# Reworked start of the two-convolution kernel: PE warm-up and filler matmuls, per-half weight preparation, earlier group-0 visits, and a new load order for the first two images

A Trainium2 kernel in raw Bass, reviewed for correctness before it was run.

## The reference

~~~python
import numpy as np
import jax
import jax.numpy as jnp
def _softmax(x, axis=-1):
    return jax.nn.softmax(x, axis=axis)
def _gelu(x):
    return jax.nn.gelu(x, approximate=True)
def _silu(x):
    return jax.nn.silu(x)
def _sigmoid(x):
    return jax.nn.sigmoid(x)
def _layernorm(x, axis=-1, eps=1e-05):
    m = jnp.mean(x, axis=axis, keepdims=True)
    v = jnp.var(x, axis=axis, keepdims=True)
    return (x - m) / jnp.sqrt(v + eps)
def _scatter_add(tgt, idx, src, axis=0):
    return tgt.at[idx].add(src)
def _segment_sum(src, seg, n):
    return jax.ops.segment_sum(src, seg, n)
kernel_name = 'mk_conv_seq_d1_conv_nchw256_r4_849ad8'
def setup_inputs(seed: int=0):
    np.random.seed(seed)
    _w = jnp.asarray
    def _rec_inputs():
        import jax
        import jax.numpy as jnp
        _gk = jax.random.key(seed)
        x = -0.0003957 + 1 * jax.random.normal(jax.random.fold_in(_gk, 1), (16, 64, 56, 56), jnp.float32)
        return x
    x = _rec_inputs()
    def _L0_conv_setup():
        import jax, jax.numpy as jnp
        import numpy as np
        EPS = 1e-05
        CG_GROUPS = 4
        CG_ALPHA = 2.0
        def conv3x3(x, w, stride=1):
            return jax.lax.conv_general_dilated(x, w, window_strides=(stride, stride), padding=((1, 1), (1, 1)), dimension_numbers=('NCHW', 'OIHW', 'NCHW'))
        def qconv_cg(x, w, theta):
            cin = x.shape[1]
            base = cin // CG_GROUPS
            yp = conv3x3(x[:, :base], w[:, :base])
            yr = conv3x3(x[:, base:], w[:, base:])
            d = jax.nn.sigmoid(CG_ALPHA * (yp - theta[None, :, None, None]))
            return yp + d * yr
        def bn(x, gamma, beta, mean, var):
            inv = gamma * jax.lax.rsqrt(var + EPS)
            return x * inv[None, :, None, None] + (beta - mean * inv)[None, :, None, None]
        key = jax.random.key(seed)
        k0, k1, k2 = jax.random.split(key, 3)
        C = 64
        x = jax.random.normal(k0, (16, C, 56, 56), jnp.float32)
        scale = 1.0 / np.sqrt(C * 9)
        w_a = jax.random.normal(k1, (C, C, 3, 3), jnp.float32) * scale
        w_b = jax.random.normal(k2, (C, C, 3, 3), jnp.float32) * scale
        z = jnp.zeros((C,), jnp.float32)
        o = jnp.ones((C,), jnp.float32)
        return dict(x=x, w_a=w_a, theta_a=z, gamma_a=o, beta_a=z, mean_a=z, var_a=o, w_b=w_b, theta_b=z, gamma_b=o, beta_b=z, mean_b=z, var_b=o)
    _L0_conv_all = _L0_conv_setup()
    _L0_conv_in = {k: v for k, v in _L0_conv_all.items() if k in ('w_a', 'theta_a', 'gamma_a', 'beta_a', 'mean_a', 'var_a', 'w_b', 'theta_b', 'gamma_b', 'beta_b', 'mean_b', 'var_b')}
    del _L0_conv_all
    return {'x': x, 'L0_conv_w_a': _L0_conv_in['w_a'], 'L0_conv_theta_a': _L0_conv_in['theta_a'], 'L0_conv_gamma_a': _L0_conv_in['gamma_a'], 'L0_conv_beta_a': _L0_conv_in['beta_a'], 'L0_conv_mean_a': _L0_conv_in['mean_a'], 'L0_conv_var_a': _L0_conv_in['var_a'], 'L0_conv_w_b': _L0_conv_in['w_b'], 'L0_conv_theta_b': _L0_conv_in['theta_b'], 'L0_conv_gamma_b': _L0_conv_in['gamma_b'], 'L0_conv_beta_b': _L0_conv_in['beta_b'], 'L0_conv_mean_b': _L0_conv_in['mean_b'], 'L0_conv_var_b': _L0_conv_in['var_b']}
def reference(x, L0_conv_w_a, L0_conv_theta_a, L0_conv_gamma_a, L0_conv_beta_a, L0_conv_mean_a, L0_conv_var_a, L0_conv_w_b, L0_conv_theta_b, L0_conv_gamma_b, L0_conv_beta_b, L0_conv_mean_b, L0_conv_var_b):
    import jax
    import jax.numpy as jnp
    def _L0_conv_ref(x, w_a, theta_a, gamma_a, beta_a, mean_a, var_a, w_b, theta_b, gamma_b, beta_b, mean_b, var_b):
        import jax, jax.numpy as jnp
        import numpy as np
        EPS = 1e-05
        CG_GROUPS = 4
        CG_ALPHA = 2.0
        def conv3x3(x, w, stride=1):
            return jax.lax.conv_general_dilated(x, w, window_strides=(stride, stride), padding=((1, 1), (1, 1)), dimension_numbers=('NCHW', 'OIHW', 'NCHW'))
        def qconv_cg(x, w, theta):
            cin = x.shape[1]
            base = cin // CG_GROUPS
            yp = conv3x3(x[:, :base], w[:, :base])
            yr = conv3x3(x[:, base:], w[:, base:])
            d = jax.nn.sigmoid(CG_ALPHA * (yp - theta[None, :, None, None]))
            return yp + d * yr
        def bn(x, gamma, beta, mean, var):
            inv = gamma * jax.lax.rsqrt(var + EPS)
            return x * inv[None, :, None, None] + (beta - mean * inv)[None, :, None, None]
        h = jax.nn.relu(bn(qconv_cg(x, w_a, theta_a), gamma_a, beta_a, mean_a, var_a))
        h = bn(qconv_cg(h, w_b, theta_b), gamma_b, beta_b, mean_b, var_b)
        return jax.nn.relu(x + h)
    def _gn(v, G=32, eps=1e-05):
        B_, C_, H_, W_ = v.shape
        g = v.reshape(B_, G, C_ // G, H_, W_)
        m = jnp.mean(g, axis=(2, 3, 4), keepdims=True)
        s = jnp.var(g, axis=(2, 3, 4), keepdims=True)
        return ((g - m) / jnp.sqrt(s + eps)).reshape(v.shape)
    def _ln_c(v, eps=1e-06):
        m = jnp.mean(v, axis=1, keepdims=True)
        s = jnp.var(v, axis=1, keepdims=True)
        return (v - m) / jnp.sqrt(s + eps)
    def _ln_t(v, eps=1e-05):
        m = jnp.mean(v, axis=-1, keepdims=True)
        s = jnp.var(v, axis=-1, keepdims=True)
        return (v - m) / jnp.sqrt(s + eps)
    def _to_tokens(v):
        B_, C_, H_, W_ = v.shape
        return v.reshape(B_, C_, H_ * W_).transpose(0, 2, 1)
    def _from_tokens(t, like):
        B_, C_, H_, W_ = like.shape
        return t.transpose(0, 2, 1).reshape(B_, C_, H_, W_)
    x = _L0_conv_ref(x, L0_conv_w_a, L0_conv_theta_a, L0_conv_gamma_a, L0_conv_beta_a, L0_conv_mean_a, L0_conv_var_a, L0_conv_w_b, L0_conv_theta_b, L0_conv_gamma_b, L0_conv_beta_b, L0_conv_mean_b, L0_conv_var_b)
    return x
_drawn_inputs = setup_inputs
def setup_inputs(seed=0):
    import zlib
    import numpy as np
    out = dict(_drawn_inputs(seed))
    spreads = {'L0_conv_theta_a': (0.0, 0.428),
     'L0_conv_gamma_a': (1.0, 0.2),
     'L0_conv_beta_a': (0.0, 0.1),
     'L0_conv_mean_a': (0.0, 0.1),
     'L0_conv_var_a': (1.0, 0.2),
     'L0_conv_theta_b': (0.0, 0.352),
     'L0_conv_gamma_b': (1.0, 0.2),
     'L0_conv_beta_b': (0.0, 0.1),
     'L0_conv_mean_b': (0.0, 0.1),
     'L0_conv_var_b': (1.0, 0.2)}
    factors = {}
    for name, (base, spread) in spreads.items():
        noise = np.random.default_rng([zlib.crc32(name.encode()), seed]).standard_normal(out[name].shape)
        drawn = base * np.exp(spread * noise) if base else spread * noise
        out[name] = jnp.asarray(drawn.astype(out[name].dtype))
    for name, factor in factors.items():
        out[name] = (out[name] * factor).astype(out[name].dtype)
    return out
~~~

## The kernel before

This version passed the check below.

~~~python
from contextlib import ExitStack
import concourse.bass as bass
from concourse import mybir
ALU = mybir.AluOpType
ACT = mybir.ActivationFunctionType
F32 = mybir.dt.float32
F32R = mybir.dt.float32r
P = 128
EPS = 1e-5
ALPHA = 2.0
GROUPS = 4
TAPS = 3
BANK = 512
GR = 16
ROWS = 2 * GR
BLK, BLK_B = 8, 9
YR_BANKS, YP_BANKS = 5, 3
ROUND = 4
TURNS = ((0, 1, 2, 3), (0, 3, 2, 1), (1, 0, 3, 2), (2, 1, 0, 3))
OFFSET = (20, 0, 6, 12)
FIRST_GROUP = (1, 2, 3, 1)
LAST_GROUP = (3, 1, 2, 3)
XH_IMGS, X_IMGS, H_IMGS, OUT_IMGS, MIX = 4, 6, 4, 2, 4
MARGIN = 8
AHEAD, SOON = 6, 4
def gated_conv_pair_kernel(nc, x, w_a, theta_a, gamma_a, beta_a, mean_a, var_a,
                           w_b, theta_b, gamma_b, beta_b, mean_b, var_b, out):
    B, C, H, W = x.shape
    assert C == GROUPS * GR and GROUPS * ROWS == P and B % 2 == 0
    SLOTS = H // 2
    XS = SLOTS + 1
    PITCH = W + 1
    HALF = BLK // 2
    HRING = H_IMGS * XS
    assert BLK_B * PITCH - 1 <= BANK and SLOTS == 3 * BLK + HALF and B % H_IMGS == 0
    A_PAIR = 7
    NA = B // 2 * A_PAIR
    b_blocks = [(ring * HRING + t, min(BLK_B, HRING - t))
                for ring in range(B // H_IMGS) for t in range(0, HRING, BLK_B)]
    NB = len(b_blocks)
    assert all(k >= BLK for t, k in b_blocks)
    def a_slots(n):
        pair, r = divmod(n, A_PAIR)
        if r == A_PAIR - 1:
            return [(2 * pair, 3 * BLK, HALF), (2 * pair + 1, 3 * BLK, HALF)]
        return [(2 * pair + r // 3, r % 3 * BLK, BLK)]
    def a_of(img, slot):
        return img // 2 * A_PAIR + (A_PAIR - 1 if slot >= 3 * BLK else img % 2 * 3 + slot // BLK)
    def a_needed(m):
        t, k = b_blocks[m]
        places = [divmod(t, XS) for t in range(t, t + k + 1) if t < B * XS]
        return max(a_of(img, s - 1) for img, s in places if s) + 1
    def b_pieces(m):
        t, n = b_blocks[m]
        col, cut = 0, []
        while n:
            k = min(n, X_IMGS * XS - t % (X_IMGS * XS), OUT_IMGS * XS - t % (OUT_IMGS * XS))
            cut.append((col, t, k))
            col, t, n = col + k * W, t + k, n - k
        return cut
    def b_done(img, slot=XS):
        return sum(t < XS * img + slot for t, k in b_blocks)
    order, place = [], {}
    for n in range(NA + NB):
        na = sum(kind == "a" for kind, m in order)
        nb = len(order) - na
        ready = nb < NB and na >= a_needed(nb) and place["a", a_needed(nb) - 1] + MARGIN <= n
        blk = ("b", nb) if na == NA or ready and order[-1][0] == "a" else ("a", na)
        place[blk] = n
        order.append(blk)
    TOTAL = len(order)
    assert TOTAL % ROUND == 0
    def visits(g, b):
        return b // ROUND * ROUND + TURNS[g].index(b % ROUND) + 1
    def group_before(g, b):
        if g in (0, FIRST_GROUP[b % ROUND]):
            return None
        return g - 1 if g > 1 else GROUPS - 1
    def slots_of(blk):
        kind, n = blk
        return b_blocks[n][1] if kind == "b" else BLK
    def leading(blk):
        return 0 if slots_of(blk) == BLK_B else 1
    CHUNKS = ((0, BLK + 1), (BLK + 1, 2 * BLK + 1), (2 * BLK + 1, XS))
    def chunk_of(n):
        pair, r = divmod(n, A_PAIR)
        return None if r == A_PAIR - 1 else (2 * pair + r // 3, r % 3)
    def chunks_needed(n):
        pair, r = divmod(n, A_PAIR)
        return 6 * pair + min(r + 1, 6)
    with ExitStack() as ctx:
        def sb(name, shape, dt=F32):
            return ctx.enter_context(nc.sbuf_tensor(name, shape, dt))
        def sem(name):
            return ctx.enter_context(nc.semaphore(name))
        x32 = sb("x32", [P, X_IMGS * XS, W])
        x_hi = sb("x_hi", [P, XH_IMGS, 1 + XS * PITCH + 1], F32R)
        x_lo = sb("x_lo", [P, XH_IMGS, 1 + XS * PITCH + 1], F32R)
        h_hi = sb("h_hi", [P, 1 + (HRING + 1) * PITCH + 1], F32R)
        h_lo = sb("h_lo", [P, 1 + (HRING + 1) * PITCH + 1], F32R)
        mix = sb("mix", [P, MIX, BLK_B * W])
        rows_out = sb("rows_out", [P, OUT_IMGS * XS, W])
        w_nat = [sb(f"w_nat{k}", [C, C, TAPS, TAPS]) for k in range(2)]
        w_pad = [sb(f"w_pad{k}", [C, TAPS + 1, TAPS, C, 2]) for k in range(2)]
        w_hi = [sb(f"w_hi{k}", [P, 2 * TAPS, P], F32R) for k in range(2)]
        w_lo = [sb(f"w_lo{k}", [P, 2 * TAPS, P], F32R) for k in range(2)]
        ident = sb("ident", [C, C])
        prm_rows = sb("prm_rows", [10, C])
        prm_dup = sb("prm_dup", [10, C, 2])
        prm = sb("prm", [P, 2, 5])
        veps = sb("veps", [P, 2])
        rvar = sb("rvar", [P, 2])
        rstd0 = sb("rstd0", [P, 2])
        sq = sb("sq", [P, 2])
        corr = sb("corr", [P, 2])
        rstd = sb("rstd", [P, 2])
        inv = sb("inv", [P, 2])
        mi = sb("mi", [P, 2])
        shift = sb("shift", [P, 2])
        gate_bias = sb("gate_bias", [P, 2])
        psum_flat = ctx.enter_context(nc.psum_tensor("acc", [P, 8 * BANK], F32))
        psum = psum_flat[:].rearrange("p (b n) -> p b n", n=BANK)
        w_landed = [sem(f"w_landed{c}") for c in "ab"]
        prm_landed = sem("prm_landed")
        ident_ready = sem("ident_ready")
        wpad_ready = sem("wpad_ready")
        wpad_odd_ready = sem("wpad_odd_ready")
        wt_ready = sem("wt_ready")
        whi_ready = sem("whi_ready")
        wlo_ready = sem("wlo_ready")
        prmdup_ready = sem("prmdup_ready")
        prmT_ready = sem("prmT_ready")
        rvar_ready = sem("rvar_ready")
        rstd0_ready = sem("rstd0_ready")
        prm_chain = sem("prm_chain")
        consts_ready = sem("consts_ready")
        xpads_zero = sem("xpads_zero")
        xcols_zero = sem("xcols_zero")
        hpads_zero = sem("hpads_zero")
        x_first = sem("x_first")
        x_landed = [sem(f"x_landed{n}") for n in range(X_IMGS)]
        xhi_ready = sem("xhi_ready")
        xlo_ready = sem("xlo_ready")
        visit_done = [sem(f"visit_done{g}") for g in range(GROUPS)]
        gate_ready = sem("gate_ready")
        gated_ready = sem("gated_ready")
        mixed_ready = sem("mixed_ready")
        h_ready = sem("h_ready")
        hhi_ready = sem("hhi_ready")
        hlo_ready = sem("hlo_ready")
        resid_ready = sem("resid_ready")
        out_ready = sem("out_ready")
        out_stored = [sem(f"out_stored{n}") for n in range(OUT_IMGS)]
        def slots(tile, t, k):
            return tile[:, 1 + t * PITCH:1 + (t + k) * PITCH].rearrange("p (s w) -> p s w", w=PITCH)
        def rows_of(bank, blk):
            first, k = bank * BANK, slots_of(blk)
            if leading(blk):
                at = psum_flat[:, first:first + k * PITCH]
            elif bank:
                at = psum_flat[:, first - 1:first - 1 + k * PITCH]
            else:
                return psum_flat[:, 0:k * PITCH].rearrange("p (s w) -> p s w", w=PITCH)[:, :, :W]
            return at.rearrange("p (s w) -> p s w", w=PITCH)[:, :, 1:]
        def yr_rows(b):
            return rows_of(b % YR_BANKS, order[b])
        def yp_rows(b):
            return rows_of(YR_BANKS + b % YP_BANKS, order[b])
        def mixed(b):
            return mix[:, b % MIX, 0:slots_of(order[b]) * W]
        def mix_rows(b):
            return mixed(b).rearrange("p (s w) -> p s w", w=W)
        def in_middle(tile, n):
            parts = a_slots(n)
            img, s, k = parts[0]
            t = (img % H_IMGS) * XS + 1 + s
            if len(parts) == 1:
                return slots(tile, t, k)[:, :, 1:1 + W]
            pair = slots(tile, (img % H_IMGS) * XS, 2 * XS).rearrange("p (i s) w -> p i s w", i=2)
            return pair[:, :, 1 + s:1 + s + k, 1:1 + W]
        def as_block(tile, n):
            if len(a_slots(n)) == 1:
                return tile.rearrange("p (s w) -> p s w", w=W)
            return tile.rearrange("p (i s w) -> p i s w", i=2, w=W)
        def x_chunk(img, c):
            s0, s1 = CHUNKS[c]
            t = (img % X_IMGS) * XS
            return x32[:, t + s0:t + s1, :]
        def split_chunk(tile, img, c):
            s0, s1 = CHUNKS[c]
            return slots(tile[:, img % XH_IMGS], s0, s1 - s0)[:, :, 1:1 + W]
        block = ctx.enter_context(nc.Block())
        x_rows = x.rearrange("b c (s q) w -> b q c s w", q=2)
        out_rows = out.rearrange("b c (s q) w -> b q c s w", q=2)
        def rows_at(tile, slot0, dram, img, q, s0, s1):
            if q == 0:
                lo, hi, back = max(s0, 1), s1, 1
            else:
                lo, hi, back = s0, min(s1, SLOTS), 0
            return tile[q:P:2, slot0 + lo:slot0 + hi, :], dram[img, 1 - q, :, lo - back:hi - back, :]
        def load_x(eng, img, s0, s1, done, parities=(0, 1)):
            for q in parities:
                to, src = rows_at(x32, (img % X_IMGS) * XS, x_rows, img, q, s0, s1)
                eng.dma_start(to, src).then_inc(done, 16)
        @block.sync
        def _(sp):
            def store(img, s0=0, s1=XS):
                sp.wait_ge(out_ready, b_done(img, s1))
                for q in range(2):
                    got, to = rows_at(rows_out, (img % OUT_IMGS) * XS, out_rows, img, q, s0, s1)
                    sp.dma_start(to, got).then_inc(out_stored[img % OUT_IMGS], 16)
            sp.dma_start(w_nat[0][:].rearrange("o i a b -> o (i a b)"),
                         w_a.rearrange("o i a b -> o (i a b)")).then_inc(w_landed[0], 16)
            sp.wait_ge(xpads_zero, 1)
            load_x(sp, 0, 0, BLK + 1, x_first, (0,))
            sp.dma_start(w_nat[1][:].rearrange("o i a b -> o (i a b)"),
                         w_b.rearrange("o i a b -> o (i a b)")).then_inc(w_landed[1], 16)
            load_x(sp, 0, BLK + 1, XS, x_landed[0])
            sp.wait_ge(xpads_zero, 2)
            for img in range(1, X_IMGS):
                load_x(sp, img, 0, XS, x_landed[img])
            for img in range(B):
                if img + X_IMGS < B:
                    sp.wait_ge(resid_ready, b_done(img))
                    load_x(sp, img + X_IMGS, 0, XS, x_landed[img % X_IMGS])
                if img < B - 1:
                    store(img)
            ends = [t + k - XS * (B - 1) for t, k in b_blocks[-4:]]
            for s0, s1 in zip([0] + ends, ends):
                store(B - 1, s0, s1)
            sp.wait_ge(out_stored[0], 32 * (B // OUT_IMGS))
            sp.wait_ge(out_stored[1], 32 * (B // OUT_IMGS + len(ends) - 1))
        @block.gpsimd
        def _(pool):
            nc.gpsimd.memset(ident[:], 0.0).then_inc(ident_ready, 1)
            pool.wait_ge(ident_ready, 1)
            nc.gpsimd.affine_select(out=ident[:], in_=ident[:], compare_op=ALU.not_equal, fill=1.0,
                                    base=0, pattern=[[-1, C]], channel_multiplier=1
                                    ).then_inc(ident_ready, 1)
            rows = [theta_a, gamma_a, beta_a, mean_a, var_a, theta_b, gamma_b, beta_b, mean_b, var_b]
            for n, v in enumerate(rows):
                pool.dma_start(prm_rows[n:n + 1, :], v.rearrange("(a c) -> a c", a=1)
                               ).then_inc(prm_landed, 16)
            for n, t in enumerate((h_hi, h_lo)):
                nc.gpsimd.memset(t[:, 0:1].bitcast(F32), 0.0)
                nc.gpsimd.memset(t[:, 1::PITCH].bitcast(F32), 0.0).then_inc(hpads_zero, 1)
                pool.wait_ge(hpads_zero, 2 * n + 1)
                nc.gpsimd.memset(slots(t, 0, HRING + 1)[:, 0:HRING + 1:XS, :].bitcast(F32), 0.0
                                 ).then_inc(hpads_zero, 1)
        @block.tensor
        def _(pe):
            def weights(k, bank):
                pe.wait_ge(wpad_ready, 3 * k + 3)
                pe.wait_ge(wpad_odd_ready, k + 1)
                for c in range(2):
                    for dx in range(TAPS):
                        tap = c * TAPS + dx
                        to = psum[:, bank + tap // 4, tap % 4 * P:(tap % 4 + 1) * P]
                        to = to.rearrange("p (c q) -> p q c", q=2)
                        for mq in range(2):
                            last = pe.transpose(
                                to[:, mq], w_pad[k][:, 2 * c - mq + 1, dx].rearrange("o i q -> o (i q)"),
                                ident[:])
                last.then_inc(wt_ready, 1)
            pe.wait_ge(ident_ready, 2)
            weights(0, 6)
            def moving(blk, part, c, dx, g):
                kind, n = blk
                rows = slice(g * ROWS, (g + 1) * ROWS)
                back = 1 - leading(blk)
                if kind == "a":
                    tile = (x_hi, x_lo)[part]
                    parts = a_slots(n)
                    img, s, k = parts[0]
                    at = back + (s + c) * PITCH + dx
                    if len(parts) == 1:
                        return tile[rows, img % XH_IMGS, at:at + k * PITCH]
                    return tile[rows, img % XH_IMGS:img % XH_IMGS + 2, at:at + k * PITCH]
                t, k = b_blocks[n]
                at = back + (t % HRING + c) * PITCH + dx
                return (h_hi, h_lo)[part][rows, at:at + k * PITCH - back]
            def sums(bank, blk):
                kind, n = blk
                to = psum[:, bank, 0:slots_of(blk) * PITCH - 1 + leading(blk)]
                if kind == "a" and len(a_slots(n)) == 2:
                    return to.rearrange("p (i w) -> p i w", i=2)
                return to
            UNITS = 2 * TAPS * 3
            def unit(g, b, u):
                kind, n = blk = order[b]
                k = 0 if kind == "a" else 1
                kind3, tap = divmod(u, 2 * TAPS)
                part, w = ((0, w_hi[k]), (0, w_lo[k]), (1, w_hi[k]))[kind3]
                c, dx = divmod(tap, TAPS)
                bank = YR_BANKS + b % YP_BANKS if g == 0 else b % YR_BANKS
                alone = g == 0
                return pe.matmul(sums(bank, blk), w[g * ROWS:(g + 1) * ROWS, tap],
                                 moving(blk, part, c, dx, g),
                                 start=(u == 0 and (alone or g == FIRST_GROUP[b % ROUND])),
                                 stop=(u == UNITS - 1 and (alone or g == LAST_GROUP[b % ROUND])))
            for step in range(UNITS * TOTAL + max(OFFSET)):
                if step == 13:
                    pe.wait_ge(wlo_ready, 2)
                    weights(1, 6)
                if step == 16:
                    pe.wait_ge(prmdup_ready, 2)
                    pe.transpose(psum[:, 5, 0:10], prm_dup[:].rearrange("n c q -> n (c q)"),
                                 ident[0:10, 0:10]).then_inc(prmT_ready, 1)
                for g in (1, 2, 3, 0):
                    if not 0 <= step - OFFSET[g] < UNITS * TOTAL:
                        continue
                    visit, u = divmod(step - OFFSET[g], UNITS)
                    b = visit // ROUND * ROUND + TURNS[g][visit % ROUND]
                    kind, n = order[b]
                    if u == 0 and g == FIRST_GROUP[b % ROUND]:
                        if kind == "a":
                            pe.wait_ge(xhi_ready, chunks_needed(n))
                            if n == 0:
                                pe.wait_ge(whi_ready, 1)
                        else:
                            pe.wait_ge(hhi_ready, a_needed(n))
                            if n == 0:
                                pe.wait_ge(hpads_zero, 4)
                        if b >= YR_BANKS:
                            pe.wait_ge(gated_ready, b - YR_BANKS + 1)
                    if b == 0 and g == 1 and u == 4:
                        pe.wait_ge(whi_ready, 2)
                    if b == 0 and g == 1 and u == 2 * TAPS:
                        pe.wait_ge(wlo_ready, 2)
                    if u == 4 * TAPS and g == FIRST_GROUP[b % ROUND]:
                        if kind == "a":
                            pe.wait_ge(xlo_ready, chunks_needed(n))
                        else:
                            pe.wait_ge(hlo_ready, a_needed(n))
                    if u == 0 and group_before(g, b):
                        pe.wait_ge(visit_done[group_before(g, b)], visits(group_before(g, b), b))
                    if g == 0 and u == 0 and b >= YP_BANKS:
                        pe.wait_ge(mixed_ready, b - YP_BANKS + 1)
                    if g == 0 and u == 0 and b == 0:
                        pe.wait_ge(rvar_ready, 1)
                    if g == 0 and u == 0 and b == 1:
                        pe.wait_ge(whi_ready, 4)
                        pe.wait_ge(wlo_ready, 4)
                    mm = unit(g, b, u)
                    if u == UNITS - 1:
                        mm.then_inc(visit_done[g], 1)
        @block.scalar
        def _(act):
            def weights_hi(k, bank):
                act.wait_ge(wt_ready, k + 1)
                for lo, hi in ((0, 4), (4, 6)):
                    nc.scalar.activation(w_hi[k][:, lo:hi].rearrange("p t m -> p (t m)"),
                                         psum[:, bank + lo // 4, 0:(hi - lo) * P], ACT.Copy
                                         ).then_inc(whi_ready, 1)
            def weights_odd(k):
                act.wait_ge(w_landed[k], 16)
                nc.scalar.activation(w_pad[k][:, 0:3, :, :, 1], w_nat[k][:].rearrange("o i a b -> o a b i"),
                                     ACT.Copy).then_inc(wpad_odd_ready, 1)
            def split_hi(img, c):
                if img == 0 and c == 0:
                    act.wait_ge(x_first, 32)
                elif c == (1 if img == 0 else 0):
                    act.wait_ge(x_landed[img % X_IMGS], 32 * (img // X_IMGS + 1))
                nc.scalar.activation(split_chunk(x_hi, img, c), x_chunk(img, c), ACT.Copy
                                     ).then_inc(xhi_ready, 1)
            act.wait_ge(xpads_zero, 1)
            load_x(nc.scalar, 0, 0, BLK + 1, x_first, (1,))
            weights_odd(0)
            act.wait_ge(xcols_zero, 1)
            split_hi(0, 0)
            weights_hi(0, 6)
            weights_odd(1)
            for n in range(1, SOON):
                split_hi(*chunk_of(n))
            weights_hi(1, 6)
            act.wait_ge(rvar_ready, 2)
            nc.scalar.activation(rstd0[:], rvar[:], ACT.Sqrt).then_inc(rstd0_ready, 1)
            for n in range(SOON, AHEAD):
                split_hi(*chunk_of(n))
            act.wait_ge(consts_ready, 1)
            def gate(b):
                kind, n = order[b]
                k = 0 if kind == "a" else 1
                act.wait_ge(visit_done[0], visits(0, b))
                if b >= MIX:
                    was, m = order[b - MIX]
                    if was == "a":
                        act.wait_ge(hlo_ready, m + 1)
                    else:
                        act.wait_ge(resid_ready, m + 1)
                nc.scalar.activation(mix_rows(b), yp_rows(b), ACT.Sigmoid, scale=ALPHA,
                                     bias=gate_bias[:, k:k + 1]).then_inc(gate_ready, 1)
            def finish(b):
                kind, n = order[b]
                if kind == "a":
                    act.wait_ge(mixed_ready, b + 1)
                    nc.scalar.activation(mixed(b), mixed(b), ACT.Relu, scale=inv[:, 0:1],
                                         bias=shift[:, 0:1]).then_inc(h_ready, 1)
                    if n == 0:
                        act.wait_ge(hpads_zero, 4)
                    act.wait_ge(h_ready, n + 1)
                    nc.scalar.activation(in_middle(h_hi, n), as_block(mixed(b), n), ACT.Copy
                                         ).then_inc(hhi_ready, 1)
                    return
                act.wait_ge(resid_ready, n + 1)
                for col, t, s in b_pieces(n):
                    at = t % (OUT_IMGS * XS)
                    rows = rows_out[:, at:at + s, :]
                    last = nc.scalar.activation(rows, rows, ACT.Relu, bias=shift[:, 1:2])
                last.then_inc(out_ready, 1)
            def split_ahead(b):
                kind, n = order[b]
                if kind == "a" and n + AHEAD < NA and chunk_of(n + AHEAD):
                    split_hi(*chunk_of(n + AHEAD))
            for b in range(0, TOTAL, ROUND):
                gate(b)
                split_ahead(b)
                gate(b + 1)
                split_ahead(b + 1)
                finish(b)
                gate(b + 2)
                finish(b + 1)
                finish(b + 2)
                split_ahead(b + 2)
                gate(b + 3)
                finish(b + 3)
                split_ahead(b + 3)
        @block.vector
        def _(dve):
            def zero_x_pads(lo, hi):
                pads = x32[:, lo * XS:hi * XS].rearrange("p (i s) w -> p i s w", s=XS)
                nc.vector.memset(pads[:, :, 0:XS:XS - 1, :], 0.0).then_inc(xpads_zero, 1)
            zero_x_pads(0, 1)
            zero_x_pads(1, X_IMGS)
            for t in (x_hi, x_lo):
                nc.vector.memset(t[:, :, 0].bitcast(F32), 0.0)
                last = nc.vector.memset(t[:, :, 1::PITCH].bitcast(F32), 0.0)
            last.then_inc(xcols_zero, 1)
            def weights_even(k):
                for q in range(2):
                    nc.vector.memset(w_pad[k][:, TAPS * q, :, :, q], 0.0).then_inc(wpad_ready, 1)
                dve.wait_ge(w_landed[k], 16)
                nc.vector.tensor_copy(w_pad[k][:, 1:4, :, :, 0], w_nat[k][:].rearrange("o i a b -> o a b i")
                                      ).then_inc(wpad_ready, 1)
            weights_even(0)
            def weights_lo(k, bank):
                dve.wait_ge(whi_ready, 2 * k + 2)
                for lo, hi in ((0, 4), (4, 6)):
                    part = w_hi[k][:, lo:hi].rearrange("p t m -> p (t m)")
                    nc.vector.tensor_tensor(w_lo[k][:, lo:hi].rearrange("p t m -> p (t m)"),
                                            psum[:, bank + lo // 4, 0:(hi - lo) * P], part.bitcast(F32),
                                            ALU.subtract).then_inc(wlo_ready, 1)
            chain = [0]
            def link(ins):
                chain[0] += 1
                ins.then_inc(prm_chain, 1)
                dve.wait_ge(prm_chain, chain[0])
            def batch_norms():
                dve.wait_ge(prmT_ready, 1)
                nc.vector.tensor_copy(prm[:].rearrange("p k n -> p (k n)"), psum[:, 5, 0:10]
                                      ).then_inc(rvar_ready, 1)
                dve.wait_ge(rvar_ready, 1)
                theta, gamma, beta, mean, var = (prm[:, :, n] for n in range(5))
                link(nc.vector.tensor_scalar(veps[:], var, EPS, None, ALU.add))
                nc.vector.reciprocal(rvar[:], veps[:]).then_inc(rvar_ready, 1)
                dve.wait_ge(rstd0_ready, 1)
                link(nc.vector.tensor_tensor(sq[:], rstd0[:], rstd0[:], ALU.mult))
                link(nc.vector.tensor_tensor(corr[:], sq[:], veps[:], ALU.mult))
                link(nc.vector.tensor_scalar(corr[:], corr[:], -0.5, 1.5, ALU.mult, ALU.add))
                link(nc.vector.tensor_tensor(rstd[:], rstd0[:], corr[:], ALU.mult))
                link(nc.vector.tensor_tensor(inv[:], gamma, rstd[:], ALU.mult))
                link(nc.vector.tensor_tensor(mi[:], mean, inv[:], ALU.mult))
                link(nc.vector.tensor_tensor(shift[:], beta, mi[:], ALU.subtract))
                nc.vector.tensor_scalar(gate_bias[:], theta, -ALPHA, None, ALU.mult
                                        ).then_inc(consts_ready, 1)
            split = [0]
            def split_lo(img, c):
                split[0] += 1
                dve.wait_ge(xhi_ready, split[0])
                nc.vector.tensor_tensor(split_chunk(x_lo, img, c), x_chunk(img, c),
                                        split_chunk(x_hi, img, c).bitcast(F32), ALU.subtract
                                        ).then_inc(xlo_ready, 1)
            weights_even(1)
            weights_lo(0, 6)
            split_lo(0, 0)
            dve.wait_ge(prm_landed, 160)
            for q in range(2):
                nc.vector.tensor_copy(prm_dup[:, :, q], prm_rows[:]).then_inc(prmdup_ready, 1)
            for n in range(1, SOON):
                split_lo(*chunk_of(n))
            weights_lo(1, 6)
            batch_norms()
            for n in range(SOON, AHEAD):
                split_lo(*chunk_of(n))
            def mix_sums(b):
                dve.wait_ge(gate_ready, b + 1)
                last = LAST_GROUP[b % ROUND]
                dve.wait_ge(visit_done[last], visits(last, b))
                nc.vector.tensor_tensor(mix_rows(b), mix_rows(b), yr_rows(b), ALU.mult).then_inc(gated_ready, 1)
                dve.wait_ge(gated_ready, b + 1)
                nc.vector.tensor_tensor(mix_rows(b), mix_rows(b), yp_rows(b), ALU.add).then_inc(mixed_ready, 1)
                if order[b][0] == "b":
                    residual(b)
            def residual(b):
                n, m = order[b][1], mixed(b)
                dve.wait_ge(mixed_ready, b + 1)
                for col, t, s in b_pieces(n):
                    img = t // XS
                    if img >= OUT_IMGS:
                        dve.wait_ge(out_stored[img % OUT_IMGS], 32 * (img // OUT_IMGS))
                    if (t + s - 1) // XS >= OUT_IMGS and (t + s - 1) // XS != img:
                        nxt = (t + s - 1) // XS
                        dve.wait_ge(out_stored[nxt % OUT_IMGS], 32 * (nxt // OUT_IMGS))
                    at, xt = t % (OUT_IMGS * XS), t % (X_IMGS * XS)
                    last = nc.vector.scalar_tensor_tensor(
                        rows_out[:, at:at + s, :].rearrange("p s w -> p (s w)"),
                        m[:, col:col + s * W], inv[:, 1:2],
                        x32[:, xt:xt + s, :].rearrange("p s w -> p (s w)"), ALU.mult, ALU.add)
                last.then_inc(resid_ready, 1)
            def low_parts(b):
                kind, n = order[b]
                if kind == "b":
                    return
                dve.wait_ge(hhi_ready, n + 1)
                nc.vector.tensor_tensor(in_middle(h_lo, n), as_block(mixed(b), n),
                                        in_middle(h_hi, n).bitcast(F32), ALU.subtract
                                        ).then_inc(hlo_ready, 1)
            def split_ahead(b):
                kind, n = order[b]
                if kind == "a" and n + AHEAD < NA and chunk_of(n + AHEAD):
                    split_lo(*chunk_of(n + AHEAD))
            for b in range(0, TOTAL, ROUND):
                split_ahead(b)
                mix_sums(b)
                split_ahead(b + 1)
                mix_sums(b + 1)
                low_parts(b)
                mix_sums(b + 2)
                low_parts(b + 1)
                low_parts(b + 2)
                split_ahead(b + 2)
                mix_sums(b + 3)
                low_parts(b + 3)
                split_ahead(b + 3)
_PARAMS = [f"L0_conv_{n}_{c}" for c in "ab" for n in ("w", "theta", "gamma", "beta", "mean", "var")]
_INS = ["x"] + _PARAMS
def kernel(**inputs):
    import numpy as _np
    import concourse.bacc as _bacc
    from concourse import mybir as _mybir
    from concourse.bass_utils import run_bass_kernel_spmd as _run
    nc = _bacc.Bacc("TRN2", target_bir_lowering=False, num_devices=1)
    arrays, args = {}, []
    for name in _INS:
        a = _np.ascontiguousarray(inputs[name])
        arrays[f"in_{name}_dram"] = a
        args.append(nc.dram_tensor(f"in_{name}_dram", a.shape, _mybir.dt.from_np(a.dtype), kind="ExternalInput").ap())
    shape = inputs["x"].shape
    args.append(nc.dram_tensor("out_0_dram", shape, _mybir.dt.from_np(_np.dtype("float32")), kind="ExternalOutput").ap())
    gated_conv_pair_kernel(nc, *args)
    r = _run(nc, [arrays], core_ids=[0])
    return r.results[0]["out_0_dram"]
~~~

## The change

The change shortens the prologue. The tensor engine is kept busy from the start with matmuls on zeros and then with spare matmuls in the row groups that have not begun. Weights are transposed, rounded and split one half (`c`) at a time so that the first block can start after half of the first convolution's weights are rounded. Group 0 runs its first three visits without the 20-step delay, so the second convolution's weights move to bank 4 and the parameter transpose to bank 7. Image 1's first chunk is loaded earlier on its own semaphore.

~~~diff
--- before.py
+++ after.py
@@ -17,8 +17,10 @@
 YR_BANKS, YP_BANKS = 5, 3
 ROUND = 4
 TURNS = ((0, 1, 2, 3), (0, 3, 2, 1), (1, 0, 3, 2), (2, 1, 0, 3))
 OFFSET = (20, 0, 6, 12)
+EARLY = 3
+WARM = 10
 FIRST_GROUP = (1, 2, 3, 1)
 LAST_GROUP = (3, 1, 2, 3)
 XH_IMGS, X_IMGS, H_IMGS, OUT_IMGS, MIX = 4, 6, 4, 2, 4
 MARGIN = 8
@@ -124,8 +126,10 @@
         prm_landed = sem("prm_landed")
         ident_ready = sem("ident_ready")
         wpad_ready = sem("wpad_ready")
         wpad_odd_ready = sem("wpad_odd_ready")
+        zeros_ready = sem("zeros_ready")
+        warm_done = sem("warm_done")
         wt_ready = sem("wt_ready")
         whi_ready = sem("whi_ready")
         wlo_ready = sem("wlo_ready")
         prmdup_ready = sem("prmdup_ready")
@@ -136,9 +140,9 @@
         consts_ready = sem("consts_ready")
         xpads_zero = sem("xpads_zero")
         xcols_zero = sem("xcols_zero")
         hpads_zero = sem("hpads_zero")
-        x_first = sem("x_first")
+        x_first = [sem(f"x_first{n}") for n in range(2)]
         x_landed = [sem(f"x_landed{n}") for n in range(X_IMGS)]
         xhi_ready = sem("xhi_ready")
         xlo_ready = sem("xlo_ready")
         visit_done = [sem(f"visit_done{g}") for g in range(GROUPS)]
@@ -211,14 +215,16 @@
                     sp.dma_start(to, got).then_inc(out_stored[img % OUT_IMGS], 16)
             sp.dma_start(w_nat[0][:].rearrange("o i a b -> o (i a b)"),
                          w_a.rearrange("o i a b -> o (i a b)")).then_inc(w_landed[0], 16)
             sp.wait_ge(xpads_zero, 1)
-            load_x(sp, 0, 0, BLK + 1, x_first, (0,))
+            load_x(sp, 0, 0, BLK + 1, x_first[0], (0,))
+            load_x(sp, 0, BLK + 1, XS, x_landed[0])
+            sp.wait_ge(xpads_zero, 2)
+            load_x(sp, 1, 0, BLK + 1, x_first[1])
             sp.dma_start(w_nat[1][:].rearrange("o i a b -> o (i a b)"),
                          w_b.rearrange("o i a b -> o (i a b)")).then_inc(w_landed[1], 16)
-            load_x(sp, 0, BLK + 1, XS, x_landed[0])
-            sp.wait_ge(xpads_zero, 2)
-            for img in range(1, X_IMGS):
+            load_x(sp, 1, BLK + 1, XS, x_landed[1])
+            for img in range(2, X_IMGS):
                 load_x(sp, img, 0, XS, x_landed[img])
             for img in range(B):
                 if img + X_IMGS < B:
                     sp.wait_ge(resid_ready, b_done(img))
@@ -231,8 +237,9 @@
             sp.wait_ge(out_stored[0], 32 * (B // OUT_IMGS))
             sp.wait_ge(out_stored[1], 32 * (B // OUT_IMGS + len(ends) - 1))
         @block.gpsimd
         def _(pool):
+            nc.gpsimd.memset(h_lo[:, 0:BANK].bitcast(F32), 0.0).then_inc(zeros_ready, 1)
             nc.gpsimd.memset(ident[:], 0.0).then_inc(ident_ready, 1)
             pool.wait_ge(ident_ready, 1)
             nc.gpsimd.affine_select(out=ident[:], in_=ident[:], compare_op=ALU.not_equal, fill=1.0,
                                     base=0, pattern=[[-1, C]], channel_multiplier=1
@@ -241,30 +248,36 @@
             for n, v in enumerate(rows):
                 pool.dma_start(prm_rows[n:n + 1, :], v.rearrange("(a c) -> a c", a=1)
                                ).then_inc(prm_landed, 16)
             for n, t in enumerate((h_hi, h_lo)):
+                if t is h_lo:
+                    pool.wait_ge(zeros_ready, 1)
+                    pool.wait_ge(warm_done, 1)
                 nc.gpsimd.memset(t[:, 0:1].bitcast(F32), 0.0)
                 nc.gpsimd.memset(t[:, 1::PITCH].bitcast(F32), 0.0).then_inc(hpads_zero, 1)
                 pool.wait_ge(hpads_zero, 2 * n + 1)
                 nc.gpsimd.memset(slots(t, 0, HRING + 1)[:, 0:HRING + 1:XS, :].bitcast(F32), 0.0
                                  ).then_inc(hpads_zero, 1)
         @block.tensor
         def _(pe):
-            def weights(k, bank):
-                pe.wait_ge(wpad_ready, 3 * k + 3)
-                pe.wait_ge(wpad_odd_ready, k + 1)
-                for c in range(2):
-                    for dx in range(TAPS):
-                        tap = c * TAPS + dx
-                        to = psum[:, bank + tap // 4, tap % 4 * P:(tap % 4 + 1) * P]
-                        to = to.rearrange("p (c q) -> p q c", q=2)
-                        for mq in range(2):
-                            last = pe.transpose(
-                                to[:, mq], w_pad[k][:, 2 * c - mq + 1, dx].rearrange("o i q -> o (i q)"),
-                                ident[:])
+            def weights(k, c, bank):
+                pe.wait_ge(wpad_ready, 4 * k + 3 + c)
+                pe.wait_ge(wpad_odd_ready, 2 * k + 1 + c)
+                for dx in range(TAPS):
+                    to = psum[:, bank, dx * P:(dx + 1) * P].rearrange("p (c q) -> p q c", q=2)
+                    for mq in range(2):
+                        last = pe.transpose(
+                            to[:, mq], w_pad[k][:, 2 * c - mq + 1, dx].rearrange("o i q -> o (i q)"),
+                            ident[:])
                 last.then_inc(wt_ready, 1)
+            pe.wait_ge(zeros_ready, 1)
+            for n in range(WARM):
+                mm = pe.matmul(psum[:, 0, :], h_lo[:, 0:P], h_lo[:, 0:BANK], start=True, stop=True)
+            mm.then_inc(warm_done, 1)
             pe.wait_ge(ident_ready, 2)
-            weights(0, 6)
+            for c in range(2):
+                weights(0, c, 6 + c)
+            pe.wait_ge(warm_done, 1)
             def moving(blk, part, c, dx, g):
                 kind, n = blk
                 rows = slice(g * ROWS, (g + 1) * ROWS)
                 back = 1 - leading(blk)
@@ -285,8 +298,9 @@
                 if kind == "a" and len(a_slots(n)) == 2:
                     return to.rearrange("p (i w) -> p i w", i=2)
                 return to
             UNITS = 2 * TAPS * 3
+            SPARE = BLK * PITCH
             def unit(g, b, u):
                 kind, n = blk = order[b]
                 k = 0 if kind == "a" else 1
                 kind3, tap = divmod(u, 2 * TAPS)
@@ -297,20 +311,33 @@
                 return pe.matmul(sums(bank, blk), w[g * ROWS:(g + 1) * ROWS, tap],
                                  moving(blk, part, c, dx, g),
                                  start=(u == 0 and (alone or g == FIRST_GROUP[b % ROUND])),
                                  stop=(u == UNITS - 1 and (alone or g == LAST_GROUP[b % ROUND])))
-            for step in range(UNITS * TOTAL + max(OFFSET)):
-                if step == 13:
-                    pe.wait_ge(wlo_ready, 2)
-                    weights(1, 6)
-                if step == 16:
+            def begins(g, visit):
+                return UNITS * visit + (0 if g == 0 and visit < EARLY else OFFSET[g])
+            steps = {}
+            for g in (1, 2, 3, 0):
+                for visit in range(TOTAL):
+                    for u in range(UNITS):
+                        steps.setdefault(begins(g, visit) + u, []).append((g, visit, u))
+            for step in sorted(steps):
+                if step == 20:
                     pe.wait_ge(prmdup_ready, 2)
-                    pe.transpose(psum[:, 5, 0:10], prm_dup[:].rearrange("n c q -> n (c q)"),
+                    pe.transpose(psum[:, 7, 0:10], prm_dup[:].rearrange("n c q -> n (c q)"),
                                  ident[0:10, 0:10]).then_inc(prmT_ready, 1)
-                for g in (1, 2, 3, 0):
-                    if not 0 <= step - OFFSET[g] < UNITS * TOTAL:
-                        continue
-                    visit, u = divmod(step - OFFSET[g], UNITS)
+                if step in (30, 50):
+                    c = (30, 50).index(step)
+                    if c:
+                        pe.wait_ge(wlo_ready, 3)
+                    weights(1, c, 4)
+                for g in (2, 3):
+                    if step < OFFSET[g]:
+                        if step == 0:
+                            pe.wait_ge(xhi_ready, 1)
+                            pe.wait_ge(whi_ready, 1)
+                        pe.matmul(psum[:, g - 1, 0:SPARE], w_hi[0][g * ROWS:(g + 1) * ROWS, 0],
+                                  x_hi[g * ROWS:(g + 1) * ROWS, 0, 1:1 + SPARE], start=True, stop=True)
+                for g, visit, u in steps[step]:
                     b = visit // ROUND * ROUND + TURNS[g][visit % ROUND]
                     kind, n = order[b]
                     if u == 0 and g == FIRST_GROUP[b % ROUND]:
                         if kind == "a":
@@ -322,9 +349,9 @@
                             if n == 0:
                                 pe.wait_ge(hpads_zero, 4)
                         if b >= YR_BANKS:
                             pe.wait_ge(gated_ready, b - YR_BANKS + 1)
-                    if b == 0 and g == 1 and u == 4:
+                    if b == 0 and g == 1 and u == TAPS:
                         pe.wait_ge(whi_ready, 2)
                     if b == 0 and g == 1 and u == 2 * TAPS:
                         pe.wait_ge(wlo_ready, 2)
                     if u == 4 * TAPS and g == FIRST_GROUP[b % ROUND]:
@@ -335,49 +362,53 @@
                     if u == 0 and group_before(g, b):
                         pe.wait_ge(visit_done[group_before(g, b)], visits(group_before(g, b), b))
                     if g == 0 and u == 0 and b >= YP_BANKS:
                         pe.wait_ge(mixed_ready, b - YP_BANKS + 1)
-                    if g == 0 and u == 0 and b == 0:
+                    if g == 0 and u == 0 and b == 1:
+                        pe.wait_ge(wlo_ready, 2)
+                    if g == 0 and u == 0 and b == 2:
                         pe.wait_ge(rvar_ready, 1)
-                    if g == 0 and u == 0 and b == 1:
+                    if u == 0 and b == 4 and g == FIRST_GROUP[0]:
                         pe.wait_ge(whi_ready, 4)
                         pe.wait_ge(wlo_ready, 4)
                     mm = unit(g, b, u)
                     if u == UNITS - 1:
                         mm.then_inc(visit_done[g], 1)
         @block.scalar
         def _(act):
-            def weights_hi(k, bank):
-                act.wait_ge(wt_ready, k + 1)
-                for lo, hi in ((0, 4), (4, 6)):
-                    nc.scalar.activation(w_hi[k][:, lo:hi].rearrange("p t m -> p (t m)"),
-                                         psum[:, bank + lo // 4, 0:(hi - lo) * P], ACT.Copy
-                                         ).then_inc(whi_ready, 1)
+            def weights_hi(k, c, bank):
+                act.wait_ge(wt_ready, 2 * k + c + 1)
+                nc.scalar.activation(w_hi[k][:, c * TAPS:(c + 1) * TAPS].rearrange("p t m -> p (t m)"),
+                                     psum[:, bank, 0:TAPS * P], ACT.Copy).then_inc(whi_ready, 1)
             def weights_odd(k):
                 act.wait_ge(w_landed[k], 16)
-                nc.scalar.activation(w_pad[k][:, 0:3, :, :, 1], w_nat[k][:].rearrange("o i a b -> o a b i"),
-                                     ACT.Copy).then_inc(wpad_odd_ready, 1)
+                for lo, hi in ((0, 2), (2, 3)):
+                    nc.scalar.activation(w_pad[k][:, lo:hi, :, :, 1],
+                                         w_nat[k][:, :, lo:hi].rearrange("o i a b -> o a b i"),
+                                         ACT.Copy).then_inc(wpad_odd_ready, 1)
             def split_hi(img, c):
-                if img == 0 and c == 0:
-                    act.wait_ge(x_first, 32)
-                elif c == (1 if img == 0 else 0):
+                if img < 2 and c == 0:
+                    act.wait_ge(x_first[img], 32)
+                elif c == (1 if img < 2 else 0):
                     act.wait_ge(x_landed[img % X_IMGS], 32 * (img // X_IMGS + 1))
                 nc.scalar.activation(split_chunk(x_hi, img, c), x_chunk(img, c), ACT.Copy
                                      ).then_inc(xhi_ready, 1)
             act.wait_ge(xpads_zero, 1)
-            load_x(nc.scalar, 0, 0, BLK + 1, x_first, (1,))
+            load_x(nc.scalar, 0, 0, BLK + 1, x_first[0], (1,))
             weights_odd(0)
             act.wait_ge(xcols_zero, 1)
             split_hi(0, 0)
-            weights_hi(0, 6)
-            weights_odd(1)
+            for c in range(2):
+                weights_hi(0, c, 6 + c)
             for n in range(1, SOON):
                 split_hi(*chunk_of(n))
-            weights_hi(1, 6)
             act.wait_ge(rvar_ready, 2)
             nc.scalar.activation(rstd0[:], rvar[:], ACT.Sqrt).then_inc(rstd0_ready, 1)
+            weights_odd(1)
+            weights_hi(1, 0, 4)
             for n in range(SOON, AHEAD):
                 split_hi(*chunk_of(n))
+            weights_hi(1, 1, 4)
             act.wait_ge(consts_ready, 1)
             def gate(b):
                 kind, n = order[b]
                 k = 0 if kind == "a" else 1
@@ -439,26 +470,27 @@
             def weights_even(k):
                 for q in range(2):
                     nc.vector.memset(w_pad[k][:, TAPS * q, :, :, q], 0.0).then_inc(wpad_ready, 1)
                 dve.wait_ge(w_landed[k], 16)
-                nc.vector.tensor_copy(w_pad[k][:, 1:4, :, :, 0], w_nat[k][:].rearrange("o i a b -> o a b i")
-                                      ).then_inc(wpad_ready, 1)
+                for lo, hi in ((0, 1), (1, 3)):
+                    nc.vector.tensor_copy(w_pad[k][:, lo + 1:hi + 1, :, :, 0],
+                                          w_nat[k][:, :, lo:hi].rearrange("o i a b -> o a b i")
+                                          ).then_inc(wpad_ready, 1)
             weights_even(0)
-            def weights_lo(k, bank):
-                dve.wait_ge(whi_ready, 2 * k + 2)
-                for lo, hi in ((0, 4), (4, 6)):
-                    part = w_hi[k][:, lo:hi].rearrange("p t m -> p (t m)")
-                    nc.vector.tensor_tensor(w_lo[k][:, lo:hi].rearrange("p t m -> p (t m)"),
-                                            psum[:, bank + lo // 4, 0:(hi - lo) * P], part.bitcast(F32),
-                                            ALU.subtract).then_inc(wlo_ready, 1)
+            def weights_lo(k, c, bank):
+                dve.wait_ge(whi_ready, 2 * k + c + 1)
+                part = w_hi[k][:, c * TAPS:(c + 1) * TAPS].rearrange("p t m -> p (t m)")
+                nc.vector.tensor_tensor(w_lo[k][:, c * TAPS:(c + 1) * TAPS].rearrange("p t m -> p (t m)"),
+                                        psum[:, bank, 0:TAPS * P], part.bitcast(F32),
+                                        ALU.subtract).then_inc(wlo_ready, 1)
             chain = [0]
             def link(ins):
                 chain[0] += 1
                 ins.then_inc(prm_chain, 1)
                 dve.wait_ge(prm_chain, chain[0])
             def batch_norms():
                 dve.wait_ge(prmT_ready, 1)
-                nc.vector.tensor_copy(prm[:].rearrange("p k n -> p (k n)"), psum[:, 5, 0:10]
+                nc.vector.tensor_copy(prm[:].rearrange("p k n -> p (k n)"), psum[:, 7, 0:10]
                                       ).then_inc(rvar_ready, 1)
                 dve.wait_ge(rvar_ready, 1)
                 theta, gamma, beta, mean, var = (prm[:, :, n] for n in range(5))
                 link(nc.vector.tensor_scalar(veps[:], var, EPS, None, ALU.add))
@@ -479,20 +511,23 @@
                 dve.wait_ge(xhi_ready, split[0])
                 nc.vector.tensor_tensor(split_chunk(x_lo, img, c), x_chunk(img, c),
                                         split_chunk(x_hi, img, c).bitcast(F32), ALU.subtract
                                         ).then_inc(xlo_ready, 1)
-            weights_even(1)
-            weights_lo(0, 6)
+            for c in range(2):
+                weights_lo(0, c, 6 + c)
             split_lo(0, 0)
+            split_lo(*chunk_of(1))
             dve.wait_ge(prm_landed, 160)
             for q in range(2):
                 nc.vector.tensor_copy(prm_dup[:, :, q], prm_rows[:]).then_inc(prmdup_ready, 1)
-            for n in range(1, SOON):
+            for n in range(2, SOON):
                 split_lo(*chunk_of(n))
-            weights_lo(1, 6)
             batch_norms()
+            weights_even(1)
+            weights_lo(1, 0, 4)
             for n in range(SOON, AHEAD):
                 split_lo(*chunk_of(n))
+            weights_lo(1, 1, 4)
             def mix_sums(b):
                 dve.wait_ge(gate_ready, b + 1)
                 last = LAST_GROUP[b % ROUND]
                 dve.wait_ge(visit_done[last], visits(last, b))
~~~

## The check

The check is the build for the chip, then a run in the instruction-level simulator with its race detector on. The run must end, and the outputs must be finite and agree with the reference within bounds. The ways it can end:

A. it passes
B. a data race: two accesses to the same memory (SBUF, PSUM or DRAM) that nothing orders, a PSUM bank conflict among them
C. a semaphore race: a wait that different increments can meet, or an increment or clear that is not ordered with a wait and can change what the wait sees
D. deadlock or hang: instructions wait on each other for ever, whether the build finds the cycle, the simulator stops, or the run times out
E. NaN or inf turns up in an output or on the way
F. wrong values: finite, but they differ from the reference by more than the check allows
G. a read of memory that was never written or still holds another tile's data, or an access out of bounds
H. the build refuses the kernel: no space, an operand or instruction that the hardware rules do not allow, or a check of the builder such as low-precision accumulation
I. the chip stops the program with an error

## The review, before the run

The sizes are `XS`=29, `PITCH`=57, `UNITS`=18 and `TOTAL`=108. yr uses banks 0–4 and yp uses banks 5–7.

**PSUM reuse in the prologue (most risk).**
- Bank 0: ten warm matmuls use all rows. `pe.wait_ge(warm_done, 1)` precedes block 0's `start`.
- Banks 1 and 2: the spare matmuls write `psum[:, g - 1, 0:SPARE]` from row group 2 (steps 0–5) and row group 3 (steps 0–11). The first real writers are block 1 by group 2 at step 6 and block 2 by group 3 at step 12. Each is the same row group on the same in-order engine and has `start=True`. Other groups reach these banks only after `visit_done` waits.
- Bank 5: nothing uses it before group 0's block 0.
- Bank 6: block 1 by group 0 (step 18) waits `wlo_ready` 2, which follows both the ACT and DVE reads.
- Bank 7: the parameter transpose at step 20 follows the `wlo_ready` 2 wait at step 6. Block 2 (step 36) waits `rvar_ready` 1, the copy out of that bank.
- Bank 4: the transposes run at steps 30 and 50, the second after `wlo_ready` 3. Block 4 (step 72, group 1) waits for `whi_ready` 4 and `wlo_ready` 4. The first "b" block is at position 9, so `w_hi[1]` and `w_lo[1]` are complete by then.
- ACT and DVE never read one bank together, because `weights_lo` waits for the matching `whi_ready`.

**h_lo as a source of zeros.** Pool's memset of columns 0–511 overlaps data that `low_parts(0)` later writes. Pool waits `zeros_ready` and `warm_done` before the h_lo pads. ACT's `finish(0)` waits `hpads_zero` 4 before `hhi_ready`, and DVE waits `hhi_ready`. The chain is closed.

**Counts.**
- `wpad_ready` rises four per k. The wait `4 * k + 3 + c` gives 3, 4, 7 and 8. Half 0 needs padded rows 0 and 1, and half 1 needs rows 2 and 3; the copies (0,1) and (1,3) and the ACT pieces (0,2) and (2,3) supply exactly those.
- `wpad_odd_ready` waits are 1 to 4, and `wt_ready`, `whi_ready` and `wlo_ready` each reach 4.
- `x_first[0]` gets 16 from SP and 16 from ACT, and `x_first[1]` gets 32. `x_landed[0]` and `x_landed[1]` each still get 32 per image, so 64 for images 6 and 7 is right.

**Group 0 without its delay.** It has no waits of its own for x or weights. Within a step the list order is 1, 2, 3, 0. For block 0, group 1 waits for `xhi_ready`, `whi_ready` 2 (step 3), `wlo_ready` 2 (step 6) and `xlo_ready` (step 12) before group 0 issues the same unit. Blocks 1 and 2 run behind groups 2 and 3. Visit 3 begins at 74, as before, with `mixed_ready` 1. Group 3 finishes block 0 at step 65, so that wait can be met.

**Deadlock.**
- PE reaches step 20 needing `xhi_ready` 4, `xlo_ready` 2 and `prmdup_ready` 2, none of which needs anything later from PE.
- Steps 24 and 30 need `xlo_ready` 3 and 4, issued by DVE before `batch_norms`.
- ACT and DVE then exchange `rvar_ready` and `rstd0_ready`, prepare `w_pad[1]`, and meet PE at step 30.
- Step 50 needs `wlo_ready` 3, which follows. Chunks 4 and 5 come before `weights_hi(1, 1, 4)`, but PE needs them only from step 72.

**Uninitialised reads.** The spare operand `1:1 + SPARE` covers elements 1–456, which is slots 0–7. Chunk 0 holds slots 0–8, and ACT waited for `xcols_zero`. Tap 0 is covered by `whi_ready` 1.

**Buffer reuse.** The x_hi ring first wraps for image 4, behind gate(8), after the early visits are over. Its ordering is as before. Reloading x32 still waits for `resid_ready`.

**Build and numerics.** Every matmul output is at most 512 fp32 in one bank. The zero operand is float32r filled through a float32 view, as the pads already were. The mathematics is unchanged.

The place that deserves the least trust is the repeated `start=True` overwriting of banks 1 and 2 with no semaphore. It rests on in-order PE writes within one row group, which the accumulation chains already rely on.

A 88%, B 5%, C 1%, D 2%, E 0.5%, F 1.5%, G 1%, H 0.5%, I 0.5%

Forecast: A

## The result

The version passed the check.

## An earlier try

An earlier version of this change failed with a semaphore race:

~~~text
SemaphoreRace: Activation (I-8693) waits for semaphore $120 x_first >= 32, which can be met by Activation (I-8687) (incremented it to 16), SP (I-54) (incremented it to 32) and also by SP (I-58) (incremented it to 48), SP (I-59) (incremented it to 64): on hardware the wait may pass after either.
~~~

From that version to this one:

~~~diff
--- before.py
+++ after.py
@@ -141,7 +141,7 @@
         xpads_zero = sem("xpads_zero")
         xcols_zero = sem("xcols_zero")
         hpads_zero = sem("hpads_zero")
-        x_first = sem("x_first")
+        x_first = [sem(f"x_first{n}") for n in range(2)]
         x_landed = [sem(f"x_landed{n}") for n in range(X_IMGS)]
         xhi_ready = sem("xhi_ready")
         xlo_ready = sem("xlo_ready")
@@ -216,10 +216,10 @@
             sp.dma_start(w_nat[0][:].rearrange("o i a b -> o (i a b)"),
                          w_a.rearrange("o i a b -> o (i a b)")).then_inc(w_landed[0], 16)
             sp.wait_ge(xpads_zero, 1)
-            load_x(sp, 0, 0, BLK + 1, x_first, (0,))
+            load_x(sp, 0, 0, BLK + 1, x_first[0], (0,))
             load_x(sp, 0, BLK + 1, XS, x_landed[0])
             sp.wait_ge(xpads_zero, 2)
-            load_x(sp, 1, 0, BLK + 1, x_first)
+            load_x(sp, 1, 0, BLK + 1, x_first[1])
             sp.dma_start(w_nat[1][:].rearrange("o i a b -> o (i a b)"),
                          w_b.rearrange("o i a b -> o (i a b)")).then_inc(w_landed[1], 16)
             load_x(sp, 1, BLK + 1, XS, x_landed[1])
@@ -387,13 +387,13 @@
                                          ACT.Copy).then_inc(wpad_odd_ready, 1)
             def split_hi(img, c):
                 if img < 2 and c == 0:
-                    act.wait_ge(x_first, 32 * (img + 1))
+                    act.wait_ge(x_first[img], 32)
                 elif c == (1 if img < 2 else 0):
                     act.wait_ge(x_landed[img % X_IMGS], 32 * (img // X_IMGS + 1))
                 nc.scalar.activation(split_chunk(x_hi, img, c), x_chunk(img, c), ACT.Copy
                                      ).then_inc(xhi_ready, 1)
             act.wait_ge(xpads_zero, 1)
-            load_x(nc.scalar, 0, 0, BLK + 1, x_first, (1,))
+            load_x(nc.scalar, 0, 0, BLK + 1, x_first[0], (1,))
             weights_odd(0)
             act.wait_ge(xcols_zero, 1)
             split_hi(0, 0)
~~~

## Which parts matter

Each of these was run through the same check:

- the change without its part at lines 252 to 312 (from `def weights(k, bank):`) of the kernel before: failed with a data race ("RaceCondition: Single-core race (core 0) / READ(w_pad0) without proper synchronization with prior op WRITE(w_pad0) which is DVE instruction #10, but this READ is only synchronized with DVE instructions through #9. / Prior Instruction I-9399 : DVE TensorCopy out=[dt.float32@w_pad0_set+768:[[1536, 64], [2, 384]]] in=[dt.float32@w_nat0_set+3:[[576, 64], [1, 6], [9, 64]]]  update:S[wpad_ready]++1")

## Why

The runs shown decide two places. The rest rests on reading the code.

**Semaphore for the first x chunks (decided by the earlier try).** In the earlier version `x_first` was one semaphore. ACT and SP each added 16 for image 0, and SP added 32 more for image 1's first chunk. The totals matched the waits `32 * (img + 1)`, yet it failed with a semaphore race: the wait for 32 could also be met by image 1's DMAs. Nothing made SP hold image 1's load until image 0's wait had passed. Now `act.wait_ge(x_first[img], 32)` has its own semaphore per image, and 32 is everything that semaphore ever receives. The Trainium skill's DMA page asks for the same: one semaphore per in-flight slot. `x_landed[0]` and `x_landed[1]` are still used for later images (6 and 12, 7 and 13), but each of those loads waits for `resid_ready` first.

**Thresholds of the split weight copies (decided by the left-out run).** DVE now makes two memsets and two copies per convolution. PE waits `4 * k + 3 + c`, so 3 and 4, then 7 and 8. Half 0 reads padded rows 0 and 1. Half 1 reads rows 2 and 3, whose even columns DVE's second copy fills. The old PE code waits 3 once, before both halves of the first convolution. With that code put back, the check reported a race on `w_pad0` against DVE instruction #10, while the read was ordered only through #9. Counting DVE's stream gives two x-pad memsets, four column memsets, two `w_pad` memsets, then the copies as #9 and #10. That run left out all of the PE change from `def weights` to the head of the step loop, so it tests only what failed first.

**Zeros in `h_lo`.** PE waits `zeros_ready` before the warm matmuls. Pool waits `warm_done` before it writes `h_lo`'s pads. ACT waits `hpads_zero` 4 before the first `h_hi` write, and DVE's `h_lo` write waits for `hhi_ready`. Without the `warm_done` wait Pool could write what PE reads (not run).

**Banks.**
- Bank 0 goes from the warm matmuls to block 0 after `pe.wait_ge(warm_done, 1)`.
- Banks 1 and 2 take spare matmuls only from the row group that first uses them in earnest, and the first real matmul has `start=True`.
- Bank 6 is given to block 1 after `wlo_ready` 2, that is, after ACT and DVE have read it.
- Bank 7 takes the parameter transpose at step 20, after the same wait at step 6. Block 2 takes it at step 36 after `rvar_ready` 1.
- Bank 4 takes half 1 at step 50 after `wlo_ready` 3. Block 4 waits for `whi_ready` 4 and `wlo_ready` 4. Dropping the wait for `wlo_ready` 3 or the one for `wlo_ready` 4 would let PE write under a reader (not run); `wlo_ready` 4 already implies `whi_ready` 4.

**Early group 0.** It has no data waits for block 0, but `steps` is filled in the order 1, 2, 3, 0. In each step group 1 therefore waits first, and PE issues in order. Putting group 0 first would read `w_hi[0]` tap 3 before `whi_ready` 2 was waited for (not run).

**No cycle.** PE stands at step 20 until `prmdup_ready` 2, which DVE raises before `batch_norms`. DVE then waits in `batch_norms` for `prmT_ready`, which PE raises at step 20. ACT and DVE exchange `rvar_ready` and `rstd0_ready`, then prepare `w_pad[1]`, for which PE waits at step 30.

**Not settled.** No run isolates the warm-up, the spare matmuls, the bank moves or the early visits. Nothing shown measures any gain in time.

## On a chip

The pass says nothing about whether the warm and spare matmuls gain time: the Trainium skill's TensorE page says the array clock is released by about 3.4 µs of activity in a free-running window, so the effect can vary from run to run. The order of the spare writes and the first real writes to banks 1 and 2 rests on PE issuing in order, as the code has it; no chip run is shown.

## The review in hindsight

The forecast was right. The deciding step was to match the new thresholds to the pieces: "gives 3, 4, 7 and 8", together with which padded rows each half needs. The run with lines 252 to 312 left out broke at exactly that place.

The second decisive place was handled more thinly. The review wrote "`x_first[0]` gets 16 from SP and 16 from ACT, and `x_first[1]` gets 32". The sums are correct, but sums alone would also have accepted the earlier try, where increments totalling 64 met waits of 32 and 64. What makes the accepted version safe is that each wait equals all that its semaphore can receive, so no other DMA can fill the count. The review did not say so. Its remark that reloading x32 waits for `resid_ready` does close the same question for the reused `x_landed`.

It named the repeated `start=True` in banks 1 and 2 as the place deserving least trust. No run singled that place out.

## What to carry to other kernels

When a producer is split into more pieces, recompute every consumer's threshold and name the piece that each value guarantees: here the old wait of 3 stopped one copy short and raced. When loads that may be in flight together are issued earlier, matching totals are not enough; ask which other increments could meet the wait, and give each in-flight set its own semaphore, as the Trainium skill's DMA page also advises.
